# A change to a kernel

A Trainium2 kernel in raw Bass. Each change is traced through the code before it is run; then its result is given, and at the end why.

## The inputs

From the reference program:

~~~python
kernel_name = 'mk_macaron_d1_jaxref_r8_4f4652'
~~~

The reference program's inputs, by name, type and shape:

~~~text
L0_attn_x: float32 [4, 256, 256]
L0_attn_Wr: float32 [256, 256]
L0_attn_Wk: float32 [256, 256]
L0_attn_Wv: float32 [256, 256]
L0_attn_Wg: float32 [256, 256]
L0_attn_Wo: float32 [256, 256]
L0_attn_time_decay: float32 [16, 16]
L0_attn_time_first: float32 [16, 16]
L0_attn_tm_k: float32 [256]
L0_attn_tm_v: float32 [256]
L0_attn_tm_r: float32 [256]
L0_attn_tm_g: float32 [256]
L0_attn_ln_w: float32 [256]
L0_attn_ln_b: float32 [256]
L0_ffn_gate_weight: float32 [16, 256]
L0_ffn_e_score_correction_bias: float32 [16]
L0_ffn_gate_proj: float32 [16, 176, 256]
L0_ffn_up_proj: float32 [16, 176, 256]
L0_ffn_down_proj: float32 [16, 256, 176]
L0_ffn_shared_gate_w: float32 [352, 256]
L0_ffn_shared_up_w: float32 [352, 256]
L0_ffn_shared_down_w: float32 [256, 352]
~~~

## The kernel

This version passes the check below. Parts that the changes do not touch are left out, as marked.

~~~python
from contextlib import ExitStack
import concourse.bass as bass
import numpy as np
from concourse import mybir
F32 = mybir.dt.float32
F32R = mybir.dt.float32r
ALU = mybir.AluOpType
ACT = mybir.ActivationFunctionType
AX_X = mybir.AxisListType.X
P = 128
BATCH, SEQ, C = 4, 256, 256
TOKENS = BATCH * SEQ
HALVES = 2
N = TOKENS // HALVES
HB = BATCH // HALVES
K = C // P
HEADS, D = 16, 16
E, I, GROUPS, TOP_GROUPS, TOP_K, N_SHARED = 16, 176, 4, 2, 6, 2
ROUTE_SCALE = 2.5
EPS = 1e-5
SHARED_TILES = -(-I * N_SHARED // P)
EXPERT_TILES = E * I // P
TILES = SHARED_TILES + EXPERT_TILES
PASSES = 2 * HALVES
STEPS = PASSES * TILES
WCOLS = 2 * K * P + C
TT = N // P
UNITS = K * D
RAW, GR, DR = 3, 3, 6
BR, IR = 3, 4
CR = 3
PR, VR, SR = 3, 4, 3
DOWN_LAG = 3
GU = 2 * K * P
C_HEAD, C_IDENT, C_GATE = 0, P, 2 * P
C_BIAS = C_GATE + K * E
C_RSTE = C_BIAS + E
C_RSTG = C_RSTE + TT * E
C_PAR = C_RSTG + TT * GROUPS
PARAMS = ("time_decay", "time_first", "tm_v", "tm_k", "tm_r", "tm_g", "ln_w", "ln_b")
C_END = C_PAR + K * len(PARAMS)
MIX = ("v", "k", "r", "g")
AT_SPLIT, AT_NORM_B, AT_DECAY = 5, 10, 14
AT_NORM_A, AT_MIX, AT_UNITS, AT_PREP = 2, 3, 6, 7
SLOTS_PER_STEP, SCAN_LAG, READ_LAG, SUM_LAG = 3, 1, 2, 4
SLOTS = UNITS + SUM_LAG
V_AHEAD, CB_AHEAD = 4, 3
AT_OUT = AT_UNITS + -(-SLOTS // SLOTS_PER_STEP)
AT_HALF_OUT = AT_UNITS + (D - 1 + SUM_LAG) // SLOTS_PER_STEP + 1
AT_NORM_O, AT_NORM_F = AT_OUT + 1, AT_OUT + 3
assert AT_NORM_F + 3 < TILES
EARLY, MIDDLE, LATE = range(3)
def norm_places():
    places = {"f1": ((AT_NORM_B, LATE), (AT_NORM_B + 1, LATE))}
    for a in range(HALVES):
        at = TILES * (a + 1)
        places[f"a{a}"] = ((at + AT_NORM_A, EARLY), (at + AT_NORM_A, LATE))
        places[f"o{a}"] = ((at + AT_NORM_O, MIDDLE), (at + AT_NORM_O + 1, EARLY))
        places[f"f{a + 2}"] = ((at + AT_NORM_F, LATE), (at + AT_NORM_F + 1, LATE))
    return places
PLACES = norm_places()
ROUTE_AT = (-1, AT_NORM_B + 2, TILES + AT_NORM_F + 2, 2 * TILES + AT_NORM_F + 2)
def downs_at(s):
    p, t = divmod(s, TILES)
    if p and t == DOWN_LAG - 2:
        return (s - DOWN_LAG, s - DOWN_LAG + 1)
    if s < DOWN_LAG or p and t == DOWN_LAG - 1:
        return ()
    return (s - DOWN_LAG,)
def means_at(s, *where):
    return [n for n in PLACES if PLACES[n][0][0] == s and PLACES[n][0][1] in where]
def variances_at(s, *where):
    return [n for n in PLACES if PLACES[n][1][0] == s and PLACES[n][1][1] in where]
def routed_at(s):
    return ROUTE_AT.index(s) if s in ROUTE_AT else None
NORM = {"f0": 0, "f1": 1, "a0": 2, "o0": 3, "f2": 4, "a1": 5, "o1": 6, "f3": 7}
def macaron(nc, x_d, w_d, aw_d, c_d, sums_d, comb_d, out_d):
    ctx = ExitStack()
    with ctx:
        def sb(name, shape, dt=F32):
            return ctx.enter_context(nc.sbuf_tensor(name, shape, dt))
        def pb(name, shape):
            return ctx.enter_context(nc.psum_tensor(name, shape, F32))
        def sem(name):
            return ctx.enter_context(nc.semaphore(name))
        cst = sb("cst", [P, C_END])
        ones_c = sb("ones_c", [P, P])
        sum_j = sb("sum_j", [P, D, P])
        head_ones = cst[:, C_HEAD:C_HEAD + P]
        ident = cst[:, C_IDENT:C_IDENT + P]
        gate_t = cst[:, C_GATE:C_GATE + K * E].rearrange("p (k e) -> p k e", k=K)
        bias = cst[:, C_BIAS:C_BIAS + E]
        def par(name, k):
            at = C_PAR + K * PARAMS.index(name) + k
            return cst[:, at:at + 1]
        eps = sb("eps", [P, 1])
        lam = sb("lam", [P, K])
        decay = sb("decay", [P, K])
        decay_t = sb("decay_t", [P, K, N])
        early = sb("early", [P, (2 + PR) * N])
        assert (2 + PR) * N == 5 * K * C
        aw_raw = early[:].rearrange("p (m k c) -> p m k c", m=5, k=K)
        aw_hi = sb("aw_hi", [P, 5, K, C], F32R)
        aw_lo = sb("aw_lo", [P, 5, K, C], F32R)
        x = sb("x", [P, K, TOKENS])
        w_raw = sb("w_raw", [P, RAW, WCOLS])
        w_hi = sb("w_hi", [P, GR, GU], F32R)
        w_lo = sb("w_lo", [P, GR, GU], F32R)
        d_hi = sb("d_hi", [P, DR, C], F32R)
        d_lo = sb("d_lo", [P, DR, C], F32R)
        h_hi = sb("h_hi", [P, 2, K, N], F32R)
        h_lo = sb("h_lo", [P, 2, K, N], F32R)
        sil = sb("sil", [P, BR, N])
        inter = sb("inter", [P, BR, N])
        in_hi = sb("in_hi", [P, IR, N], F32R)
        in_lo = sb("in_lo", [P, IR, N], F32R)
        cb = sb("cb", [P, CR, N])
        var_t = sb("var_t", [P, N // 32, 32])
        sd = sb("sd", [P, N // 32])
        rsd = sb("rsd", [P, N // 32])
        rstd = sb("rstd", [P, N])
        score = sb("score", [P, TT, E])
        choice = sb("choice", [P, TT, E])
        pair = sb("pair", [P, 2, TT * GROUPS, 2])
        g4 = sb("g4", [P, 8, TT, GROUPS])
        g1 = sb("g1", [P, 8, TT])
        rt = sb("rt", [P, 5, TT, E])
        top8 = sb("top8", [P, TT, 8])
        comb = sb("comb", [P, TT, E])
        comb_t = sb("comb_t", [E, N])
        ha = sb("ha", [P, K, N])
        hf = ha
        xx = sb("xx", [P, K, N])
        xm = sb("xm", [P, 2, K, N])
        xc, sq = xm[:, 0], xm[:, 1]
        xm_hi = sb("xm_hi", [P, 2, K, N], F32R)
        xm_lo = sb("xm_lo", [P, 2, K, N], F32R)
# ... lines 138 to 144 left out
        Y = pb("Y", [P, K, N])
        G = [pb("G0", [P, N]), pb("G1", [P, N])]
        U = [pb("U0", [P, N]), pb("U1", [P, N])]
        A = [pb("A0", [P, N]), pb("A1", [P, N])]
        O = A[1]
# ... lines 150 to 181 left out
        def half_x(half):
            return x[:, :, half * N:(half + 1) * N]
        cb_count = {x: ((x % TILES - SHARED_TILES + 1) * P - 1) // I - (x % TILES - SHARED_TILES) * P // I + 1
                    for x in range(STEPS) if x % TILES >= SHARED_TILES}
        def cb_value(s):
            slot = experts_before(s) % CR
            return 16 * sum(c for x, c in cb_count.items() if x <= s and experts_before(x) % CR == slot)
        def over_k(ap):
            return ap.unsqueeze(1).broadcast_to([P, K, N])
        def experts_before(s):
            return s // TILES * EXPERT_TILES + max(0, s % TILES - SHARED_TILES)
        def is_expert(s):
            return s % TILES >= SHARED_TILES
        def slots_of(p, t):
            if p not in (1, 2) or not AT_UNITS <= t < AT_OUT:
                return ()
            first = (t - AT_UNITS) * SLOTS_PER_STEP
            return tuple(n for n in range(first, first + SLOTS_PER_STEP) if n < SLOTS)
        @block.sync
        def _(sp):
            sp.dma_start(half_x(0), x_d[:, :, 0:N]).then_inc(x_loaded[0], 16)
            def load_vb(a, n):
                i = UNITS * a + n
                if n >= UNITS:
                    return
                k, j = divmod(n, D)
                if i >= VR:
                    sp.wait_ge(kv_done, i - VR + 1)
                rows = proj["v"][j::D, k, :]
                sp.dma_start(vb[:, i % VR, :], rows.unsqueeze(1).broadcast_to([P // D, D, N])).then_inc(
                    vb_loaded[i % VR], 16)
            def pieces(s):
                first = (s % TILES - SHARED_TILES) * P
                at = first
                while at < first + P:
                    e = at // I
                    end = min((e + 1) * I, first + P)
                    yield e, at - first, end - first
                    at = end
            def load_cb(s):
                p, t = divmod(s, TILES)
                if s < 0 or not is_expert(s):
                    return
                if t == SHARED_TILES:
# ... lines 226 to 239 left out
            for s in range(STEPS + V_AHEAD):
                load_cb(s - CB_AHEAD)
                vp, vt = divmod(s - V_AHEAD, TILES)
                if vp in (1, 2) and vt == AT_UNITS:
                    sp.wait_ge(proj_out, K * (len(MIX) * (vp - 1) + 1))
                    for n in range(VR - 1):
# ... lines 246 to 266 left out
        def _(pool):
# ... lines 268 to 274 left out
            def split_w(s):
                pool.wait_ge(w_loaded[s % RAW], 16 * (s // RAW + 1))
                pool.wait_ge(w_hi_done, s + 1)
                if s >= GR:
                    pool.wait_ge(u_done, s - GR + 1)
                nc.gpsimd.tensor_tensor(w_lo[:, s % GR, :], w_raw[:, s % RAW, 0:GU],
                                        w_hi[:, s % GR, :].bitcast(F32), ALU.subtract).then_inc(w_lo_done, 1)
            def scale(s):
                n = experts_before(s)
                pool.wait_ge(sil_done, s + 1)
                pool.wait_ge(cb_loaded[n % CR], cb_value(s))
                nc.gpsimd.tensor_tensor(sil[:, s % BR, :], sil[:, s % BR, :], cb[:, n % CR, :],
                                        ALU.mult).then_inc(scaled_done, 1)
            def slot(a, n):
                n -= READ_LAG
                i = UNITS * a + n
                if 0 <= n < UNITS:
                    pool.wait_ge(r_masked, a + 1)
                    pool.wait_ge(scan_done, i + 1)
                    if i >= PR:
                        pool.wait_ge(red_done, i - PR + 1)
                    nc.gpsimd.tensor_tensor(rs[:, i % PR, :], proj["r"][:, n // D, :], state[:, i % SR, 0:N],
                                            ALU.mult).then_inc(rs_done, 1)
            def og_low(a, k):
                pool.wait_ge(og_hi_done, K * a + k + 1)
                nc.gpsimd.tensor_tensor(og_lo[:, k, :], og[:, k, :], og_hi[:, k, :].bitcast(F32),
                                        ALU.subtract).then_inc(og_lo_done, 1)
            split_w(0)
            split_w(1)
            for s in range(STEPS):
# ... lines 305 to 314 left out
                if p in (1, 2):
                    if t == AT_HALF_OUT:
                        og_low(a, 0)
                    if t == AT_OUT - 1:
                        og_low(a, 1)
        @block.scalar
        def _(act):
            act.dma_start(cst[:], c_d).then_inc(c_loaded, 16)
            def set_decay():
                act.wait_ge(c_loaded, 16)
                nc.scalar.activation(lam[:], cst[:, C_PAR:C_PAR + K], ACT.Exp).then_inc(lam_done, 1)
                act.wait_ge(lam_done, 1)
                nc.scalar.activation(decay[:], lam[:], ACT.Exp, scale=-1.0).then_inc(decay_done, 1)
            def norm_squares(n):
                for k in range(K):
                    act.wait_ge(ln_xc, K * n + k + 1)
                    nc.scalar.activation(sq[:, k, :], xc[:, k, :], ACT.Square).then_inc(ln_sq, 1)
            def norm_root(n):
                act.wait_ge(ln_turned, n + 1)
                if n:
                    act.wait_ge(ln_rsd, n)
                else:
                    act.wait_ge(eps_set, 1)
                nc.scalar.activation(sd[:], var_t[:, :, 0], ACT.Sqrt, bias=eps[:, 0:1]).then_inc(ln_sd, 1)
            def h_high(p):
                act.wait_ge(ln_h, NORM[f"f{p}"] + 1)
                if p >= 2:
                    act.wait_ge(u_done, (p - 1) * TILES)
                nc.scalar.copy(h_hi[:, p % 2], hf[:]).then_inc(h_hi_done, 1)
            def route(p):
                act.wait_ge(logits_done, p + 1)
                if p:
                    act.wait_ge(comb_done, p)
                nc.scalar.activation(score[:], A[0][:, 0:TT * E].rearrange("p (t e) -> p t e", t=TT),
                                     ACT.Tanh, scale=0.5).then_inc(tanh_done, 1)
            def route_out(p):
                act.wait_ge(comb_tr, p + 1)
                if p:
                    act.wait_ge(comb_stored, 16 * p)
                nc.scalar.copy(comb_t[:], A[1][0:E, :]).then_inc(comb_t_done, 1)
            def w_high(s):
                act.wait_ge(w_loaded[s % RAW], 16 * (s // RAW + 1))
                if s >= GR:
                    act.wait_ge(u_done, s - GR + 1)
                nc.scalar.copy(w_hi[:, s % GR, :], w_raw[:, s % RAW, 0:GU]).then_inc(w_hi_done, 1)
            def down_high(s):
                act.wait_ge(w_loaded[s % RAW], 16 * (s // RAW + 1))
                if s >= DR:
                    act.wait_ge(down_done, K * (s - DR + 1))
                nc.scalar.copy(d_hi[:, s % DR, :], w_raw[:, s % RAW, GU:WCOLS]).then_inc(d_hi_done, 1)
            def tile(s):
                act.wait_ge(g_done, s + 1)
                if s >= BR:
                    act.wait_ge(up_done, s - BR + 1)
                nc.scalar.activation(sil[:, s % BR, :], G[s % 2][:], ACT.Silu).then_inc(sil_done, 1)
            def tile_high(s):
                act.wait_ge(up_done, s + 1)
                if s >= IR:
                    act.wait_ge(down_done, K * (s - IR + 1))
                nc.scalar.copy(in_hi[:, s % IR, :], inter[:, s % BR, :]).then_inc(in_hi_done, 1)
            def mix_high(a, m):
                i = len(MIX) * a + m
                act.wait_ge(xm_done, 2 * (i + 1))
                if i >= 2:
                    act.wait_ge(proj_mm, K * (i - 1))
                if m < 2 and a:
                    act.wait_ge(wo_mm, K * a)
                nc.scalar.copy(xm_hi[:, m % 2], xm[:, m % 2]).then_inc(xm_hi_done, 1)
            def project_out(a, m):
                for k in range(K):
                    i = K * (len(MIX) * a + m) + k
                    act.wait_ge(proj_mm, i + 1)
                    if a:
                        act.wait_ge(o_gated, K)
                    func = ACT.Tanh if MIX[m] == "g" else ACT.Copy
                    nc.scalar.activation(proj[MIX[m]][:, k, :], A[k][:], func,
                                         scale=0.5 if MIX[m] == "g" else 1.0).then_inc(proj_out, 1)
            def og_high(a, k):
                act.wait_ge(o_gated, K * a + k + 1)
                nc.scalar.copy(og_hi[:, k, :], og[:, k, :]).then_inc(og_hi_done, 1)
            def y_copy(a):
                for k in range(K):
                    act.wait_ge(wo_mm, K * a + k + 1)
                    if a:
                        act.wait_ge(ln_xc, K * (NORM["o0"] + 1))
                    nc.scalar.copy(ysb[:, k, :], A[k][:]).then_inc(y_out, 1)
            set_decay()
            norm_squares(0)
            for s in range(2):
                w_high(s)
                down_high(s)
            norm_root(0)
            h_high(0)
            route(0)
            for s in range(STEPS):
                p, t = divmod(s, TILES)
                a = p - 1
                tile(s)
                if s:
                    tile_high(s - 1)
                for n in means_at(s, EARLY):
                    norm_squares(NORM[n])
                if s + 2 < STEPS:
                    w_high(s + 2)
                    down_high(s + 2)
                if p in (1, 2) and t in (AT_MIX + 2, AT_MIX + 3):
                    project_out(a, 2 * (t - AT_MIX - 2))
                if p in (1, 2) and t == AT_MIX + 2:
                    mix_high(a, 2)
                if p in (1, 2) and t == AT_MIX:
                    mix_high(a, 0)
                    mix_high(a, 1)
                if (q := routed_at(s - 3)) is not None:
                    route_out(q)
                for n in means_at(s, MIDDLE, LATE):
                    norm_squares(NORM[n])
                for n in variances_at(s, EARLY, LATE):
                    norm_root(NORM[n])
                    if n[0] == "f":
                        h_high(int(n[1]))
                if (q := routed_at(s)) is not None:
                    route(q)
                if p == 0:
                    if 0 <= t - AT_SPLIT < 5:
                        act.wait_ge(aw_loaded, 16)
                        nc.scalar.copy(aw_hi[:, t - AT_SPLIT], aw_raw[:, t - AT_SPLIT]).then_inc(aw_hi_done, 1)
                if p in (1, 2):
                    if t in (AT_MIX + 2, AT_MIX + 3):
                        project_out(a, 2 * (t - AT_MIX - 2) + 1)
                    if t == AT_MIX + 2:
                        mix_high(a, 3)
                    if t == AT_HALF_OUT:
                        og_high(a, 0)
                    if t == AT_OUT - 1:
                        og_high(a, 1)
                    if t == AT_OUT:
                        y_copy(a)
            tile_high(STEPS - 1)
        @block.vector
        def _(dve):
            steps = [0]
            def step(ins):
                steps[0] += 1
                ins.then_inc(route_step, 1)
            def so_far():
                dve.wait_ge(route_step, steps[0])
            def norm_source(name):
                kind, i = name[0], int(name[1])
                if kind == "o":
                    dve.wait_ge(y_out, K * (i + 1))
                    return ysb
                if kind == "a":
                    dve.wait_ge(ffn_added, K * (i + 1))
                elif i < 2:
                    dve.wait_ge(x_loaded[i], 16)
                else:
                    dve.wait_ge(att_added, K * (i - 1))
                return half_x(i % HALVES)
            def norm_sum(name):
                n, src = NORM[name], norm_source(name)
                if n:
                    dve.wait_ge(ln_var, n)
                nc.vector.tensor_tensor(sq[:, 0, :], src[:, 0, :], src[:, 1, :], ALU.add).then_inc(ln_sum, 1)
            def norm_center(name):
                n, src = NORM[name], norm_source(name)
                dve.wait_ge(ln_mean, n + 1)
                if n:
                    dve.wait_ge(ln_sq, K * n)
                    dve.wait_ge(ln_h, n)
                for k in range(K):
                    nc.vector.tensor_tensor(xc[:, k, :], src[:, k, :], A[0][:],
                                            ALU.subtract).then_inc(ln_xc, 1)
            def norm_square_sum(name):
                n = NORM[name]
                dve.wait_ge(ln_sq, K * (n + 1))
                nc.vector.tensor_tensor(sq[:, 0, :], sq[:, 0, :], sq[:, 1, :], ALU.add).then_inc(ln_sqsum, 1)
            def norm_turn(name):
                n = NORM[name]
                dve.wait_ge(ln_var, n + 1)
                if n:
                    dve.wait_ge(ln_sd, n)
                nc.vector.transpose(var_t[:].rearrange("p a b -> p (a b)"), A[1][:]).then_inc(ln_turned, 1)
            def norm_scale(name, dst):
                n = NORM[name]
                dve.wait_ge(ln_sd, n + 1)
                if n:
                    dve.wait_ge(ln_rstd, n)
                nc.vector.reciprocal(rsd[:], sd[:]).then_inc(ln_rsd, 1)
                dve.wait_ge(ln_rsd, n + 1)
                if n:
                    dve.wait_ge(ln_h, n)
                nc.vector.transpose(rstd[:].rearrange("p (a b) -> p a b", b=32),
                                    rsd[:].unsqueeze(2).broadcast_to([P, N // 32, 32])).then_inc(ln_rstd, 1)
                dve.wait_ge(ln_rstd, n + 1)
                dve.wait_ge(ln_xc, K * (n + 1))
                nc.vector.tensor_tensor(dst, xc, over_k(rstd[:]), ALU.mult).then_inc(ln_h, 1)
            def ffn_scale(p):
                if p:
                    dve.wait_ge(logits_done, p)
                    dve.wait_ge(h_hi_done, p)
                    dve.wait_ge(h_lo_done, p)
                norm_scale(f"f{p}", hf[:])
            def ffn_low(p):
                dve.wait_ge(h_hi_done, p + 1)
                if p >= 2:
                    dve.wait_ge(u_done, (p - 1) * TILES)
                nc.vector.tensor_tensor(h_lo[:, p % 2], hf[:], h_hi[:, p % 2].bitcast(F32),
                                        ALU.subtract).then_inc(h_lo_done, 1)
# ... lines 523 to 541 left out
            def choose_groups(p):
                dve.wait_ge(tanh_done, p + 1)
                if p:
                    dve.wait_ge(comb_done, p)
                step(nc.vector.tensor_scalar(score[:], score[:], 0.5, 0.5, ALU.mult, ALU.add))
                so_far()
                step(nc.vector.tensor_tensor(choice[:], score[:], bias.unsqueeze(1).broadcast_to([P, TT, E]),
                                             ALU.add))
                so_far()
                by_two = choice[:].rearrange("p t (g a b) -> p (t g) a b", g=GROUPS, b=2)
                step(nc.vector.tensor_tensor(pair[:, 0], by_two[:, :, :, 0], by_two[:, :, :, 1], ALU.max))
                step(nc.vector.tensor_tensor(pair[:, 1], by_two[:, :, :, 0], by_two[:, :, :, 1], ALU.min))
                so_far()
                flat4 = [g4[:, i].rearrange("p t g -> p (t g)") for i in range(8)]
                step(nc.vector.tensor_tensor(flat4[0], pair[:, 0, :, 0], pair[:, 0, :, 1], ALU.max))
                step(nc.vector.tensor_tensor(flat4[1], pair[:, 0, :, 0], pair[:, 0, :, 1], ALU.min))
                step(nc.vector.tensor_tensor(flat4[2], pair[:, 1, :, 0], pair[:, 1, :, 1], ALU.max))
                so_far()
                step(nc.vector.tensor_tensor(flat4[7], flat4[1], flat4[2], ALU.max))
                so_far()
                step(nc.vector.tensor_tensor(flat4[3], flat4[0], flat4[7], ALU.add))
                so_far()
                gs = g4[:, 3]
                a, b, c, d = (gs[:, :, i] for i in range(GROUPS))
                hi1, lo1, hi2, lo2, thr, cnt, hi, lo = (g1[:, i] for i in range(8))
                step(nc.vector.tensor_tensor(hi1, a, b, ALU.max))
                step(nc.vector.tensor_tensor(lo1, a, b, ALU.min))
                step(nc.vector.tensor_tensor(hi2, c, d, ALU.max))
                step(nc.vector.tensor_tensor(lo2, c, d, ALU.min))
                so_far()
                step(nc.vector.tensor_tensor(lo, lo1, lo2, ALU.max))
                step(nc.vector.tensor_tensor(hi, hi1, hi2, ALU.min))
                so_far()
                step(nc.vector.tensor_tensor(thr, hi, lo, ALU.max))
                so_far()
            def choose_experts(p):
                gs = g4[:, 3]
                top(gs, g1[:, 4], TOP_GROUPS, cst[:, C_RSTG:C_RSTG + TT * GROUPS], g4[:, 4], g4[:, 5],
                    g4[:, 6], g1[:, 5])
                so_far()
                in_group = g4[:, 4].rearrange("p t g -> p (t g)").unsqueeze(2).broadcast_to(
                    [P, TT * GROUPS, E // GROUPS])
                step(nc.vector.tensor_tensor(rt[:, 0].rearrange(by_expert, g=GROUPS),
                                             choice[:].rearrange(by_expert, g=GROUPS), in_group, ALU.mult))
                so_far()
                for tt in range(TT):
                    step(nc.vector.max(out=top8[:, tt, :], in_=rt[:, 0, tt, :]))
                so_far()
            def weigh_experts(p):
                top(rt[:, 0], top8[:, :, TOP_K - 1], TOP_K, cst[:, C_RSTE:C_RSTE + TT * E],
                    rt[:, 1], rt[:, 2], rt[:, 3], g1[:, 5])
                so_far()
                total, scale = g1[:, 5], g1[:, 6]
                step(nc.vector.tensor_tensor(rt[:, 4], rt[:, 1], score[:], ALU.mult))
                so_far()
                step(nc.vector.tensor_reduce(total, rt[:, 4], AX_X, ALU.add))
                so_far()
                step(nc.vector.tensor_scalar(total, total, 1e-20, None, ALU.add))
                so_far()
                step(nc.vector.reciprocal(scale, total))
                so_far()
                step(nc.vector.tensor_tensor(rt[:, 3], rt[:, 4], scale.unsqueeze(2).broadcast_to([P, TT, E]),
                                             ALU.mult))
                so_far()
                if p:
                    dve.wait_ge(comb_tr, p)
                nc.vector.tensor_scalar(comb[:], rt[:, 3], ROUTE_SCALE, None, ALU.mult).then_inc(comb_done, 1)
            def tile(s):
                if is_expert(s):
                    dve.wait_ge(scaled_done, experts_before(s) + 1)
                else:
                    dve.wait_ge(sil_done, s + 1)
                dve.wait_ge(u_done, s + 1)
                if s >= BR:
                    dve.wait_ge(in_lo_done, s - BR + 1)
                nc.vector.tensor_tensor(inter[:, s % BR, :], sil[:, s % BR, :], U[s % 2][:], ALU.mult).then_inc(up_done, 1)
            def down_low(s):
                dve.wait_ge(d_hi_done, s + 1)
                if s >= DR:
                    dve.wait_ge(down_done, K * (s - DR + 1))
                nc.vector.tensor_tensor(d_lo[:, s % DR, :], w_raw[:, s % RAW, GU:WCOLS],
                                        d_hi[:, s % DR, :].bitcast(F32), ALU.subtract).then_inc(d_lo_done, 1)
            def tile_low(s):
                dve.wait_ge(in_hi_done, s + 1)
                if s >= IR:
                    dve.wait_ge(down_done, K * (s - IR + 1))
                nc.vector.tensor_tensor(in_lo[:, s % IR, :], inter[:, s % BR, :],
                                        in_hi[:, s % IR, :].bitcast(F32), ALU.subtract).then_inc(in_lo_done, 1)
            def add_ffn(p):
                for k in range(K):
                    dve.wait_ge(down_done, K * ((p + 1) * TILES - 1) + k + 1)
                    xk = half_x(p % HALVES)[:, k, :]
                    nc.vector.scalar_tensor_tensor(out=xk, in0=Y[:, k, :], scalar=0.5, in1=xk, op0=ALU.mult,
                                                   op1=ALU.add).then_inc(ffn_added, 1)
            def shift(a):
                h4 = ha[:].rearrange("p k (b t) -> p (k b) t", t=SEQ)
                x4 = xx[:].rearrange("p k (b t) -> p (k b) t", t=SEQ)
                dve.wait_ge(ln_h, NORM[f"a{a}"] + 1)
                nc.vector.tensor_tensor(x4[:, :, 1:SEQ], h4[:, :, 0:SEQ - 1], h4[:, :, 1:SEQ],
                                        ALU.subtract).then_inc(xx_done, 1)
                nc.vector.tensor_tensor(x4[:, :, 0:1], h4[:, :, 1:2], h4[:, :, 0:1],
                                        ALU.subtract).then_inc(xx_done, 1)
            def mix(a, m):
                i = len(MIX) * a + m
                dve.wait_ge(xx_done, 2 * (a + 1))
                if i >= 2:
                    dve.wait_ge(xm_hi_done, i - 1)
                    dve.wait_ge(xm_lo_done, i - 1)
                if m == 1 and a:
                    dve.wait_ge(og_hi_done, K * a)
                    dve.wait_ge(og_lo_done, K * a)
# ... lines 653 to 656 left out
            def gate(a):
                dve.wait_ge(proj_out, K * len(MIX) * (a + 1))
                nc.vector.tensor_scalar(proj["g"][:], proj["g"][:], 0.5, 0.5, ALU.mult,
                                        ALU.add).then_inc(gate_sig, 1)
            def mix_low(a, m):
                i = len(MIX) * a + m
                dve.wait_ge(xm_hi_done, i + 1)
                if i >= 2:
                    dve.wait_ge(proj_mm, K * (i - 1))
                if m < 2 and a:
                    dve.wait_ge(wo_mm, K * a)
                nc.vector.tensor_tensor(xm_lo[:, m % 2], xm[:, m % 2], xm_hi[:, m % 2].bitcast(F32),
                                        ALU.subtract).then_inc(xm_lo_done, 1)
            def before_units(a):
                dve.wait_ge(proj_out, K * (len(MIX) * a + MIX.index("r") + 1))
                for k in range(K):
                    nc.vector.scalar_tensor_tensor(
                        out=xx[:, k, :], in0=proj["r"][:, k, :], scalar=par("time_first", k),
                        in1=proj["k"][:, k, :], op0=ALU.mult, op1=ALU.mult).then_inc(ruk_done, 1)
                dve.wait_ge(ruk_done, K * (a + 1))
                nc.vector.memset(proj["r"][:].rearrange("p k (b t) -> p (k b) t", t=SEQ)[:, :, 0:1],
                                 0.0).then_inc(r_masked, 1)
            def own_value(a, k):
                dve.wait_ge(diag_mm, K * a + k + 1)
                nc.vector.tensor_tensor(ha[:, k, :], A[0][:], proj["v"][:, k, :], ALU.mult).then_inc(diag_v, 1)
            def add_diag(a, k):
                i = K * a + k
                dve.wait_ge(red_done, UNITS * a + D * (k + 1))
                dve.wait_ge(diag_v, i + 1)
                nc.vector.tensor_tensor(ysb[:, k, :], O[:], ha[:, k, :], ALU.add).then_inc(o_added, 1)
                dve.wait_ge(o_added, i + 1)
                dve.wait_ge(gate_sig, a + 1)
                nc.vector.tensor_tensor(og[:, k, :], ysb[:, k, :], proj["g"][:, k, :],
                                        ALU.mult).then_inc(o_gated, 1)
            def scan(a, n):
                i = UNITS * a + n
                dve.wait_ge(kv_done, i + 1)
                if i >= SR:
                    dve.wait_ge(rs_done, i - SR + 1)
                nc.vector.tensor_tensor_scan(state[:, i % SR, 1:N + 1], decay_t[:, n // D, :], kv[:, i % 2, :],
                                             0.0, ALU.mult, ALU.add).then_inc(scan_done, 1)
            def outer(a, n):
                i = UNITS * a + n
                if n == 0:
                    dve.wait_ge(proj_out, K * (len(MIX) * a + MIX.index("k") + 1))
                dve.wait_ge(vb_loaded[i % VR], 16 * (i // VR + 1))
                if i >= 2:
                    dve.wait_ge(scan_done, i - 1)
                nc.vector.tensor_tensor(kv[:, i % 2, :], proj["k"][:, n // D, :], vb[:, i % VR, :],
                                        ALU.mult).then_inc(kv_done, 1)
            def slot(a, n):
                if 0 <= n - SCAN_LAG < UNITS:
                    scan(a, n - SCAN_LAG)
                if n < UNITS:
                    outer(a, n)
                if n == D - 1 + SUM_LAG:
                    add_diag(a, 0)
            def out_scale(a):
                norm_scale(f"o{a}", xx[:])
                dve.wait_ge(ln_h, NORM[f"o{a}"] + 1)
                for k in range(K):
                    nc.vector.tensor_scalar(ha[:, k, :], xx[:, k, :], par("ln_w", k), par("ln_b", k),
                                            ALU.mult, ALU.add).then_inc(z_step, 1)
                dve.wait_ge(z_step, K * (a + 1))
                for k in range(K):
                    xk = x[:, k, a * N:(a + 1) * N]
                    nc.vector.tensor_tensor(xk, xk, ha[:, k, :], ALU.add).then_inc(att_added, 1)
            def units_begin():
                dve.wait_ge(dt_done, K)
                dve.wait_ge(state0_set, 1)
                dve.wait_ge(aw_hi_done, 5)
                dve.wait_ge(aw_lo_done, 5)
            def attention_scale(a):
                if a:
                    dve.wait_ge(att_added, K * a)
                norm_scale(f"a{a}", ha[:])
                shift(a)
            def spread_decay():
                dve.wait_ge(decay_done, 1)
                dve.wait_ge(dt_set, 2)
                for k in range(K):
                    nc.vector.tensor_scalar(decay_t[:, k, :], decay_t[:, k, :], decay[:, k:k + 1], None,
                                            ALU.mult).then_inc(dt_done, 1)
            norm_sum("f0")
            norm_center("f0")
            norm_square_sum("f0")
            norm_turn("f0")
            ffn_scale(0)
            ffn_low(0)
            down_low(0)
            down_low(1)
            choose_groups(0)
            for s in range(STEPS):
                p, t = divmod(s, TILES)
                a, slots = p - 1, slots_of(p, t)
                if p in (1, 2) and t == AT_UNITS:
                    units_begin()
                for n in slots[:2]:
                    slot(a, n)
                if t == DOWN_LAG - 2 and p:
                    add_ffn(p - 1)
                    if p in (1, 2):
                        norm_sum(f"a{a}")
                for n in means_at(s, EARLY, MIDDLE, LATE):
                    if n[0] == "o":
                        norm_sum(n)
                    norm_center(n)
                for n in means_at(s, EARLY):
                    norm_square_sum(n)
                for n in variances_at(s, EARLY, LATE):
                    norm_turn(n)
                    if n[0] == "f":
                        ffn_scale(int(n[1]))
                    elif n[0] == "o":
                        out_scale(a)
                        norm_sum(f"f{p + 1}")
                    else:
                        attention_scale(a)
                if (q := routed_at(s - 1)) is not None:
                    choose_experts(q)
                if p in (1, 2) and t == AT_MIX:
                    mix(a, 0)
                    mix(a, 1)
                tile(s)
                if p in (1, 2) and t == AT_UNITS:
                    before_units(a)
                for n in slots[2:]:
                    slot(a, n)
                for n in means_at(s, MIDDLE, LATE):
                    norm_square_sum(n)
                if s + 2 < STEPS:
                    down_low(s + 2)
                if s:
                    tile_low(s - 1)
                for n in variances_at(s, LATE):
                    if n[0] == "f":
                        ffn_low(int(n[1]))
                if (q := routed_at(s)) is not None:
                    choose_groups(q)
                if (q := routed_at(s - 1)) is not None:
                    weigh_experts(q)
                if p == 0:
                    if t == AT_NORM_B - 1:
                        norm_sum("f1")
                    if 0 <= t - AT_SPLIT < 5:
                        m = t - AT_SPLIT
                        dve.wait_ge(aw_hi_done, m + 1)
                        nc.vector.tensor_tensor(aw_lo[:, m], aw_raw[:, m], aw_hi[:, m].bitcast(F32),
                                                ALU.subtract).then_inc(aw_lo_done, 1)
                    if t == AT_DECAY:
                        spread_decay()
                if p in (1, 2):
                    if t == AT_MIX:
                        mix_low(a, 0)
                        mix_low(a, 1)
                    if t == AT_MIX + 1:
                        mix(a, 2)
                        mix(a, 3)
                    if t == AT_MIX + 2:
                        mix_low(a, 2)
                        mix_low(a, 3)
                    if t == AT_PREP:
                        gate(a)
                    if AT_PREP <= t < AT_PREP + K:
                        own_value(a, t - AT_PREP)
                    if t == AT_OUT - 1:
                        add_diag(a, 1)
            tile_low(STEPS - 1)
            add_ffn(PASSES - 1)
        @block.tensor
        def _(pe):
            def three(out, w_h, w_l, m_h, m_l, first, last):
                nc.tensor.matmul(out, w_h, m_h, start=first, stop=False)
                nc.tensor.matmul(out, w_l, m_h, start=False, stop=False)
                return nc.tensor.matmul(out, w_h, m_l, start=False, stop=last)
            def norm_mean(name):
                n = NORM[name]
                pe.wait_ge(ln_sum, n + 1)
                if n:
                    pe.wait_ge(ln_xc, K * n)
                nc.tensor.matmul(A[0][:], ones_c[:], sq[:, 0, :], start=True, stop=True).then_inc(ln_mean, 1)
            def norm_var(name):
                n = NORM[name]
                pe.wait_ge(ln_sqsum, n + 1)
                if n:
                    pe.wait_ge(ln_turned, n)
                nc.tensor.matmul(A[1][:], ones_c[:], sq[:, 0, :], start=True, stop=True).then_inc(ln_var, 1)
            def logits(p):
                pe.wait_ge(ln_h, NORM[f"f{p}"] + 1)
                for tt in range(TT):
                    for k in range(K):
                        mm = nc.tensor.matmul(A[0][:, tt * E:(tt + 1) * E], hf[:, k, tt * P:(tt + 1) * P],
                                              gate_t[:, k, :], start=(k == 0), stop=(k == K - 1))
                mm.then_inc(logits_done, 1)
            def turn_comb(p):
                pe.wait_ge(ln_turned, NORM[f"f{p}"] + 1)
                pe.wait_ge(comb_done, p + 1)
                for tt in range(TT):
                    mm = nc.tensor.transpose(A[1][0:E, tt * P:(tt + 1) * P], comb[:, tt], ident)
                mm.then_inc(comb_tr, 1)
            def gate_up(s, gu):
                p = s // TILES
                bank, done, free = ((G, g_done, sil_done), (U, u_done, up_done))[gu]
                pe.wait_ge(w_lo_done, s + 1)
                if s % TILES == 0:
                    pe.wait_ge(h_hi_done, p + 1)
                    pe.wait_ge(h_lo_done, p + 1)
                if s >= 2:
                    pe.wait_ge(free, s - 1)
                for k in range(K):
                    at = (gu * K + k) * P
                    mm = three(bank[s % 2][:], w_hi[:, s % GR, at:at + P], w_lo[:, s % GR, at:at + P],
                               h_hi[:, p % 2, k, :], h_lo[:, p % 2, k, :], k == 0, k == K - 1)
                mm.then_inc(done, 1)
            def down(s):
                p, t = divmod(s, TILES)
                pe.wait_ge(d_lo_done, s + 1)
                pe.wait_ge(in_hi_done, s + 1)
                pe.wait_ge(in_lo_done, s + 1)
                if t == 0 and p:
                    pe.wait_ge(ffn_added, K * p)
                for c in range(K):
                    cols = slice(c * P, (c + 1) * P)
                    mm = three(Y[:, c, :], d_hi[:, s % DR, cols], d_lo[:, s % DR, cols],
                               in_hi[:, s % IR, :], in_lo[:, s % IR, :], t == 0, t == TILES - 1)
                    mm.then_inc(down_done, 1)
            def project(a, m):
                i = len(MIX) * a + m
                pe.wait_ge(xm_hi_done, i + 1)
                pe.wait_ge(xm_lo_done, i + 1)
                pe.wait_ge(aw_lo_done, m + 1)
                for c in range(K):
                    if m == 0:
                        pe.wait_ge(ln_turned, NORM[f"a{a}"] + 1)
                    else:
                        pe.wait_ge(proj_out, K * (i - 1) + c + 1)
                    for k in range(K):
                        cols = slice(c * P, (c + 1) * P)
                        mm = three(A[c][:], aw_hi[:, m, k, cols], aw_lo[:, m, k, cols],
                                   xm_hi[:, m % 2, k, :], xm_lo[:, m % 2, k, :], k == 0, k == K - 1)
                    mm.then_inc(proj_mm, 1)
            def diag(a, k):
                pe.wait_ge(sum_loaded, 16)
                pe.wait_ge(ruk_done, K * a + k + 1)
                pe.wait_ge(proj_out, K * len(MIX) * (a + 1))
                if k:
                    pe.wait_ge(diag_v, K * a + k)
                nc.tensor.matmul(A[0][:], head_ones, xx[:, k, :], start=True, stop=True).then_inc(diag_mm, 1)
            def slot(a, n):
                n -= SUM_LAG
                if not 0 <= n < UNITS:
                    return
                i = UNITS * a + n
                k, j = divmod(n, D)
                pe.wait_ge(rs_done, i + 1)
                if j == 0:
                    pe.wait_ge(sum_loaded, 16)
                    pe.wait_ge(proj_out, K * len(MIX) * (a + 1))
                    if k:
                        pe.wait_ge(o_added, K * a + k)
                nc.tensor.matmul(O[:], sum_j[:, j, :], rs[:, i % PR, :], start=(j == 0),
                                 stop=(j == D - 1)).then_inc(red_done, 1)
            def out_project(a):
                pe.wait_ge(diag_v, K * (a + 1))
                for k in range(K):
                    pe.wait_ge(og_hi_done, K * a + k + 1)
                    pe.wait_ge(og_lo_done, K * a + k + 1)
                    for c in range(K):
                        cols = slice(c * P, (c + 1) * P)
                        if c:
                            pe.wait_ge(o_added, K * (a + 1))
                        mm = three(A[c][:], aw_hi[:, 4, k, cols], aw_lo[:, 4, k, cols],
                                   og_hi[:, k, :], og_lo[:, k, :], k == 0, k == K - 1)
                        if k == K - 1:
                            mm.then_inc(wo_mm, 1)
            def others(s, where):
                p, t = divmod(s, TILES)
                a = p - 1
                for n in means_at(s, where):
                    if n[0] != "o":
                        pe.wait_ge(tanh_done, p + 1)
                    norm_mean(n)
                for n in variances_at(s, where):
                    if n[0] != "o":
                        pe.wait_ge(comb_t_done, p + 1)
                    norm_var(n)
                if where == LATE and (q := routed_at(s)) is not None:
                    logits(q)
                if where == MIDDLE and (q := routed_at(s - 3)) is not None:
                    turn_comb(q)
                if where != EARLY and p in (1, 2) and t in (AT_MIX + 2, AT_MIX + 3):
                    project(a, 2 * (t - AT_MIX - 2) + (where == LATE))
                if where == LATE and p in (1, 2):
                    if AT_PREP <= t < AT_PREP + K:
                        diag(a, t - AT_PREP)
                    if t == AT_OUT:
                        out_project(a)
            pe.wait_ge(ones_set, 1)
            norm_mean("f0")
            norm_var("f0")
            pe.wait_ge(c_loaded, 16)
            logits(0)
            for s in range(STEPS + DOWN_LAG - 1):
                p, t = divmod(s, TILES)
                a, slots = p - 1, slots_of(p, t)
                if s < STEPS:
                    gate_up(s, 0)
                    others(s, EARLY)
                for n in slots[:1]:
                    slot(a, n)
                for d in downs_at(s):
                    down(d)
                if s >= STEPS:
                    continue
                others(s, MIDDLE)
                for n in slots[1:2]:
                    slot(a, n)
                gate_up(s, 1)
                for n in slots[2:]:
                    slot(a, n)
                others(s, LATE)
def constants():
    c = np.zeros((P, C_END), np.float32)
    head = np.arange(P) // D
    c[:, C_HEAD:C_HEAD + P] = head[:, None] == head[None, :]
    c[:, C_IDENT:C_IDENT + P] = np.eye(P)
    sums = np.zeros((P, D, P), np.float32)
    for j in range(D):
        sums[:, j, :] = (head[:, None] == head[None, :]) & (np.arange(P) % D == j)[None, :]
    c[:, C_RSTE:C_RSTE + TT * E] = np.arange(TT * E) % E != 0
    c[:, C_RSTG:C_RSTG + TT * GROUPS] = np.arange(TT * GROUPS) % GROUPS != 0
    return c, sums
def kernel(**inputs):
    import concourse.bacc as bacc
    from concourse.bass_utils import run_bass_kernel_spmd
    a = {n.removeprefix("L0_"): np.asarray(v) for n, v in inputs.items()}
    x = np.ascontiguousarray(a["attn_x"].reshape(TOKENS, K, P).transpose(2, 1, 0))
    pad = np.zeros((SHARED_TILES * P - I * N_SHARED, C), np.float32)
    def rows(shared, routed):
        return np.concatenate([shared, pad, routed.reshape(E * I, C)])
    gate = rows(a["ffn_shared_gate_w"], a["ffn_gate_proj"]).reshape(TILES, P, K, P).transpose(0, 3, 2, 1)
    up = rows(a["ffn_shared_up_w"], a["ffn_up_proj"]).reshape(TILES, P, K, P).transpose(0, 3, 2, 1)
    down = rows(a["ffn_shared_down_w"].T, a["ffn_down_proj"].transpose(0, 2, 1)).reshape(TILES, P, C)
    w = np.concatenate([gate.reshape(TILES, P, K * P), up.reshape(TILES, P, K * P), down], axis=2)
    aw = np.stack([a[f"attn_W{m}"].T.reshape(K, P, C).transpose(1, 0, 2) for m in (*MIX, "o")], axis=1)
    c, sums = constants()
    c[:, C_GATE:C_GATE + K * E] = a["ffn_gate_weight"].T.reshape(K, P, E).transpose(1, 0, 2).reshape(P, K * E)
    c[:, C_BIAS:C_BIAS + E] = a["ffn_e_score_correction_bias"]
    for n, name in enumerate(PARAMS):
        c[:, C_PAR + K * n:C_PAR + K * (n + 1)] = a[f"attn_{name}"].reshape(K, P).T
    nc = bacc.Bacc("TRN2", target_bir_lowering=False, num_devices=1)
    arrays, args = {}, []
    for name, v in (("x", x), ("w", w), ("aw", aw), ("consts", c), ("sums", sums)):
        v = np.ascontiguousarray(v)
        arrays[f"in_{name}_dram"] = v
        args.append(nc.dram_tensor(f"in_{name}_dram", v.shape, mybir.dt.from_np(v.dtype), kind="ExternalInput").ap())
    args.append(nc.dram_tensor("comb_dram", (E, N), F32, kind="Internal").ap())
    args.append(nc.dram_tensor("out_0_dram", (P, K, TOKENS), F32, kind="ExternalOutput").ap())
    macaron(nc, *args)
    r = run_bass_kernel_spmd(nc, [arrays], core_ids=[0])
    out = r.results[0]["out_0_dram"]
    return np.ascontiguousarray(out.transpose(2, 1, 0)).reshape(BATCH, SEQ, C)
~~~

## The check

Each version is built for the chip and then run in the instruction-level simulator with its race detector on. The run must end, and the outputs must be finite and agree with the reference within bounds. A version can fail by a data race, a semaphore race, a deadlock, NaN or inf, wrong values, a read of memory that it has not written, or a refusal by the build. The simulator fills memory that was never written with NaN and refuses most reads of bytes that still belong to an earlier tile.

## Change 1, to the kernel above

~~~diff
--- before.py
+++ after.py
@@ -54,12 +54,12 @@
     places = {"f1": ((AT_NORM_B, LATE), (AT_NORM_B + 1, LATE))}
     for a in range(HALVES):
         at = TILES * (a + 1)
-        places[f"a{a}"] = ((at + AT_NORM_A, EARLY), (at + AT_NORM_A, LATE))
+        places[f"a{a}"] = ((at + AT_NORM_A, EARLY), (at + AT_NORM_A + 1, EARLY))
         places[f"o{a}"] = ((at + AT_NORM_O, MIDDLE), (at + AT_NORM_O + 1, EARLY))
         places[f"f{a + 2}"] = ((at + AT_NORM_F, LATE), (at + AT_NORM_F + 1, LATE))
     return places
 PLACES = norm_places()
-ROUTE_AT = (-1, AT_NORM_B + 2, TILES + AT_NORM_F + 2, 2 * TILES + AT_NORM_F + 2)
+ROUTE_AT = (-2, AT_NORM_B + 2, TILES + AT_NORM_F + 2, 2 * TILES + AT_NORM_F + 2)
 def downs_at(s):
     p, t = divmod(s, TILES)
     if p and t == DOWN_LAG - 2:
@@ -424,8 +424,6 @@
                 if p in (1, 2) and t == AT_MIX:
                     mix_high(a, 0)
                     mix_high(a, 1)
-                if (q := routed_at(s - 3)) is not None:
-                    route_out(q)
                 for n in means_at(s, MIDDLE, LATE):
                     norm_squares(NORM[n])
                 for n in variances_at(s, EARLY, LATE):
@@ -434,6 +432,8 @@
                         h_high(int(n[1]))
                 if (q := routed_at(s)) is not None:
                     route(q)
+                if (q := routed_at(s - 3)) is not None:
+                    route_out(q)
                 if p == 0:
                     if 0 <= t - AT_SPLIT < 5:
                         act.wait_ge(aw_loaded, 16)
@@ -746,6 +746,7 @@
             down_low(0)
             down_low(1)
             choose_groups(0)
+            choose_experts(0)
             for s in range(STEPS):
                 p, t = divmod(s, TILES)
                 a, slots = p - 1, slots_of(p, t)
@@ -753,6 +754,8 @@
                     units_begin()
                 for n in slots[:2]:
                     slot(a, n)
+                if s:
+                    tile_low(s - 1)
                 if t == DOWN_LAG - 2 and p:
                     add_ffn(p - 1)
                     if p in (1, 2):
@@ -786,14 +789,12 @@
                     norm_square_sum(n)
                 if s + 2 < STEPS:
                     down_low(s + 2)
-                if s:
-                    tile_low(s - 1)
                 for n in variances_at(s, LATE):
                     if n[0] == "f":
                         ffn_low(int(n[1]))
                 if (q := routed_at(s)) is not None:
                     choose_groups(q)
-                if (q := routed_at(s - 1)) is not None:
+                if (q := routed_at(s - 2)) is not None:
                     weigh_experts(q)
                 if p == 0:
                     if t == AT_NORM_B - 1:
@@ -942,7 +943,7 @@
                     norm_var(n)
                 if where == LATE and (q := routed_at(s)) is not None:
                     logits(q)
-                if where == MIDDLE and (q := routed_at(s - 3)) is not None:
+                if where == LATE and (q := routed_at(s - 3)) is not None:
                     turn_comb(q)
                 if where != EARLY and p in (1, 2) and t in (AT_MIX + 2, AT_MIX + 3):
                     project(a, 2 * (t - AT_MIX - 2) + (where == LATE))
~~~

### Trace

1. Hunks in order.
 - `places[f"a{a}"]`: the variance place moves from (at+2, LATE) to (at+3, EARLY); touches `A[1]`, `var_t`, `sd`, ln_var, ln_turned, ln_sd.
 - `ROUTE_AT[0]`: -1 becomes -2.
 - ACT: `route_out` moves after `norm_root`/`route` (`comb_t`, comb_tr, comb_t_done).
 - DVE prologue: `choose_experts(0)` added (`g4`, `rt`, `top8`, route_step).
 - DVE: `tile_low(s - 1)` moves up, ahead of `add_ffn`, the norms and `tile(s)` (`in_lo`, in_lo_done).
 - DVE: `weigh_experts` goes from `routed_at(s - 1)` to `routed_at(s - 2)` (`comb`, comb_done).
 - PE: `turn_comb` goes from MIDDLE to LATE (`A[1]`, comb_tr).

2. Numbers: SHARED_TILES = 3, EXPERT_TILES = 22, TILES = 25, STEPS = 100, AT_OUT = 18, AT_NORM_O = 19, AT_NORM_F = 21. `ROUTE_AT` is (-2, 12, 48, 73). The place of a0 is mean at s=27, variance at s=28; of a1, 52 and 53.

3. Routing of pass 0. `routed_at(s - 1)` equals -2 only for s=-1, so the loop never calls `choose_experts(0)`; the prologue line does. Does it read ready data? `choose_groups` ends with `so_far()` after `thr`, and `cst` arrived before `logits(0)`, whose chain logits_done, tanh_done the DVE waits on. `weigh_experts(0)` runs at s=0, `turn_comb(0)` on PE at s=1 LATE, `route_out(0)` on ACT at the end of s=1. PE waits `comb_done, p + 1`, produced at DVE step 0. ACT waits `comb_tr`, and PE reaches it after `gate_up(1, 1)`, which needs nothing later from ACT. The first expert tile is s=3, so comb_t is available beforehand; load_cb is partly left out.

4. Routing of pass 1: logits and `choose_groups` at s=12, experts at 13, weights at 14, turn at 15. Can `score` or `rt` be overwritten between? `route(p)` waits `comb_done, p`, and the next `choose_groups` is at s=48. That one is closed. `A[1]` at s=15 follows `ln_turned` of f1, waited on in `turn_comb`; the next user, norm_var of a0, waits `comb_t_done, p + 1` = 2.

5. `tile_low` early: does it wait on something behind it? It waits `in_hi_done, s`; ACT increments it in `tile_high(s - 1)`, after ACT `tile(s)`, which needs PE `gate_up(s, 0)`. At s=1 this needs w_lo of tile 1, split before the loop. At s=11, gate_up(11, 0) follows PE step 10 LATE `norm_mean("f1")`, whose ln_sum comes from DVE step 9. ACT's step 10 `norm_squares` waits ln_xc from DVE step 10, already issued. At s=25, h_lo_done 2 comes from s=11. No cycle here. Slot reuse is still held by `down_done` in `tile_low` and `in_lo_done` in `tile`.

6. Variance of a0 at s=28. PE: `gate_up(28, 0)`, then `others(28, EARLY)` calls `norm_var("a0")`, waiting on ln_sqsum 3 from DVE step 27; it can run. DVE at s=28: `tile_low(27)`, then `norm_turn("a0")`, then `attention_scale(0)`, and only after that `mix(a, 0)`. Inside, `norm_scale` begins with `dve.wait_ge(ln_sd, n + 1)`, n = 2, so ln_sd must reach 3.

7. Who increments ln_sd? Only ACT's `norm_root`. ACT at s=28, t=3=AT_MIX, goes: `tile(28)`, `tile_high(27)`, `w_high(30)`, `down_high(30)`, then `if p in (1, 2) and t == AT_MIX: mix_high(a, 0)`, and only later `for n in variances_at(s, EARLY, LATE): norm_root(NORM[n])`. So `mix_high(0, 0)` is met first, and it waits `xm_done, 2`.

8. Could xm_done reach 2 another way? The body of mix is partly left out, but xm is mixed from `xx`: the printed `dve.wait_ge(xx_done, 2 * (a + 1))` requires `shift(0)`, called from `attention_scale(0)` after `norm_scale`. Mix of a=0 is also first called at t=3, behind that wait in the DVE stream. Thus ACT waits for DVE's mix, DVE waits for ln_sd 3, and ln_sd 3 sits behind ACT's wait. Previously norm_root ran at t=2, a step ahead of mix_high.

9. Does anything fail before s=28? `add_ffn(0)` at s=26 waits for down(24), whose in_lo comes from `tile_low(24)` at s=25. Steps 3 to 5 left no unordered access. The PE order at s=27 is unchanged for the mean.

10. Weighing: one certain cycle, ACT `mix_high(0, 0)` on xm_done against DVE `norm_scale("a0")` on ln_sd, at step 28 on every schedule, since each engine executes its waits in stream order. The routing and tile_low moves look sound. The forecast is a hang.

Verdict before the run: it deadlocks (chance of passing: 2 in 100).

### Result

The version deadlocked.

~~~text
DeadlockException: Deadlock detected!
simulate(): machine quiescent with 7 timeline(s) still parked — deadlock:
  Core 0: ACT waits for DVE, DVE waits for ACT.
  Core 0: ACT is stuck at I-2059 (TensorCopy, kernel.py:382): xm_done (Sem154) is 0 and must be >= 2. DVE I-3544 (TensorScalarPtr, kernel.py:654) would add 1, but comes 8 instructions after I-3532, where DVE is stuck; 15 more instructions would add to it.
  Core 0: DVE is stuck at I-3532 (EventSemaphore, just before kernel.py:502): ln_sd (Sem128) is 2 and must be >= 3. ACT I-2064 (Activation, kernel.py:338) would add 1, but comes 4 instructions after I-2059, where ACT is stuck; 5 more instructions would add to it.
  Core 0: PE is stuck at I-5850 (EventSemaphore, just before kernel.py:830): xm_hi_done (Sem155) is 0 and must be >= 1. ACT I-2059 (TensorCopy, kernel.py:382) would add 1, but ACT is stuck at it; 7 more instructions would add to it.
  Core 0: SP is stuck at I-224 (DMACopy, kernel.py:254): d_lo_done (Sem137) is 30 and must be >= 31. DVE I-3555 (TensorTensor, kernel.py:622) would add 1, but comes 15 instructions after I-3532, where DVE is stuck; 69 more instructions would add to it.
  Core 0: PL is stuck at I-937 (EventSemaphore, just before kernel.py:286): sil_done (Sem141) is 29 and must be >= 30. ACT I-2067 (Activation, kernel.py:369) would add 1, but comes 7 instructions after I-2059, where ACT is stuck; 70 more instructions would add to it.
~~~

## Trying a fix

Steps 6 to 8 found it: ACT parks at `mix_high(0, 0)`, xm_done 0 against 2, while DVE parks in `norm_scale("a0")`, ln_sd 2 against 3. The new variance place needs `norm_root` first, so ACT's first two `mix_high` calls belong after the variance loop.

~~~diff
--- before.py
+++ after.py
@@ -422,7 +422,4 @@
                 if p in (1, 2) and t == AT_MIX + 2:
                     mix_high(a, 2)
-                if p in (1, 2) and t == AT_MIX:
-                    mix_high(a, 0)
-                    mix_high(a, 1)
                 for n in means_at(s, MIDDLE, LATE):
                     norm_squares(NORM[n])
@@ -431,4 +428,7 @@
                     if n[0] == "f":
                         h_high(int(n[1]))
+                if p in (1, 2) and t == AT_MIX:
+                    mix_high(a, 0)
+                    mix_high(a, 1)
                 if (q := routed_at(s)) is not None:
                     route(q)
~~~

At steps 28 and 53 `norm_root` now precedes `mix_high`, and its ln_turned comes from DVE ahead of the ln_sd wait, so both halves proceed. No other mean, variance or route falls at t = 3, so nothing else changes order. The remaining risk is a fault hidden beyond step 28: routing at 48 to 51 and the early `tile_low` during the slots. Their printed waits still hold; left-out Pool and SP lines leave some doubt. Chance of passing: 90 in 100.

The patched version passed the check.

The run confirms that both halves pass step `AT_MIX` and that the routing of passes 2 and 3 and the early `tile_low` hold to the end in the simulator; the patched version was not run on a chip. The patch cures the fault, since `norm_root` no longer stands behind a wait that depends on it. It takes back no line of the change, and the printed lines show no second place to mend.

## Why change 1 failed

The rule comes from the code and the message: each engine meets its waits in stream order, so an increment that stands behind a wait cannot release it.

In the first passing kernel the same ACT order was protected by the variance place (at+2, LATE): `norm_root` ran in the step before `AT_MIX`.

A chip would hang too: the waits are in the program, and the Trainium skill's page "Debugging Trainium Hangs" names unsatisfiable semaphore waits as a cause.

The trace in hindsight. Step 7 decided it, by reading ACT's order at step 28; steps 6 and 8 close the circle.

Step 8 rested on the partly left-out `mix`; the message settles it, since the increment of xm_done lies after the place where DVE is stuck. Step 3 leaned on the partly left-out `load_cb`.

The deadlocked run showed only that the early `tile_low` and the routing of passes 0 and 1 do not block before step 28. The patched version ran on through the routing of passes 2 and 3 and passed, so the check found no second fault behind the first.

To carry over. When a stage of a software pipeline moves, compare, on each engine, where its increments now stand against any wait ahead of them in that engine's stream that depends on them through another engine.
